# A change to a kernel

A Trainium2 kernel in Tile for eight cores. Each change is traced through the code before it is run; then its result is given, and at the end why.

## The inputs

From the reference program:

~~~python
kernel_name = 'mk_xattn_seq_d2_seqx_r2_5af85a'
~~~

The reference program's inputs, by name, type and shape, before any split over the cores:

~~~text
x: bfloat16 [16, 256, 512]
ctx_1024: bfloat16 [16, 256, 512]
L0_xattn_ln1_g: bfloat16 [512]
L0_xattn_ln1_b: bfloat16 [512]
L0_xattn_ln2_g: bfloat16 [512]
L0_xattn_ln2_b: bfloat16 [512]
L0_xattn_ln3_g: bfloat16 [512]
L0_xattn_ln3_b: bfloat16 [512]
L0_xattn_a1_wq: bfloat16 [512, 512]
L0_xattn_a1_wk: bfloat16 [512, 512]
L0_xattn_a1_wv: bfloat16 [512, 512]
L0_xattn_a1_wo: bfloat16 [512, 512]
L0_xattn_a1_bo: bfloat16 [512]
L0_xattn_a2_wq: bfloat16 [512, 512]
L0_xattn_a2_wk: bfloat16 [512, 512]
L0_xattn_a2_wv: bfloat16 [512, 512]
L0_xattn_a2_wo: bfloat16 [512, 512]
L0_xattn_a2_bo: bfloat16 [512]
L0_xattn_ff_w1: bfloat16 [512, 4096]
L0_xattn_ff_b1: bfloat16 [4096]
L0_xattn_ff_w2: bfloat16 [2048, 512]
L0_xattn_ff_b2: bfloat16 [512]
L0_xattn_d_q1: bfloat16 [1]
L0_xattn_d_k1: bfloat16 [1]
L0_xattn_d_v1: bfloat16 [1]
L0_xattn_d_w1: bfloat16 [1]
L0_xattn_d_q2: bfloat16 [1]
L0_xattn_d_k2: bfloat16 [1]
L0_xattn_d_v2: bfloat16 [1]
L0_xattn_d_w2: bfloat16 [1]
L1_xattn_ln1_w: bfloat16 [512]
L1_xattn_ln1_b: bfloat16 [512]
L1_xattn_ln2_w: bfloat16 [512]
L1_xattn_ln2_b: bfloat16 [512]
L1_xattn_Wq: bfloat16 [512, 512]
L1_xattn_bq: bfloat16 [512]
L1_xattn_Wk: bfloat16 [512, 512]
L1_xattn_bk: bfloat16 [512]
L1_xattn_Wv: bfloat16 [512, 512]
L1_xattn_bv: bfloat16 [512]
~~~

## The kernel

This version passes the check below.

~~~python
import concourse.tile as tile
from concourse import mybir
from concourse.masks import make_identity
from concourse.kernels.custom_comms.mesh import tile_mesh_allgather_device
F32 = mybir.dt.float32
BF = mybir.dt.bfloat16
F16 = mybir.dt.float16
I8 = mybir.dt.int8
A = mybir.AluOpType
AF = mybir.ActivationFunctionType
AX = mybir.AxisListType
D = 512
N = 256
NB = 2
SCALE0 = 32 ** -0.5
MAGIC = 1024.0
def input_shard_spec():
    s = ("core_a", "core_b", "hbm")
    return {"x": (s, None, None), "ctx_1024": (s, None, None)}
def kernel(tc, ins, outs):
    nc = tc.nc
    I = {k.replace("L0_xattn_", "a_").replace("L1_xattn_", "l_"): v for k, v in ins.items()}
    out = outs[0]
    with (
        tc.sbuf_pool(name="const", bufs=1) as cp,
        tc.sbuf_pool(name="work", bufs=2) as wp,
        tc.sbuf_pool(name="soft", bufs=3) as sp,
        tc.psum_pool(name="psS", bufs=2) as psS,
        tc.psum_pool(name="psM", bufs=2) as psM,
        tc.psum_pool(name="psA", bufs=1) as psA,
        tc.psum_pool(name="psT", bufs=1) as psT,
    ):
        def load_w(name, ncols=D, rows=D, tag=None):
            k = rows // 128
            t = cp.tile([128, k, ncols], BF, name=name, tag=tag or name)
            nc.sync.dma_start(out=t[:], in_=I[name][:, :].rearrange("(k p) n -> p k n", p=128))
            return t
        def load_T(ap, cols, name):
            t = cp.tile([128, D // 128, cols], BF, name=name)
            nc.sync.dma_start_transpose(t[:], ap)
            return t
        x0 = []
        for b in range(NB):
            t = cp.tile([128, 2, D], BF, name=f"x0_{b}")
            nc.sync.dma_start(out=t[:], in_=I["x"][b, :, :].rearrange("(t p) d -> p t d", p=128))
            x0.append(t)
        rows = ["a_ln1_g", "a_ln1_b", "a_ln2_g", "a_ln2_b", "a_ln3_g", "a_ln3_b",
                "l_ln1_w", "l_ln1_b", "l_ln2_w", "l_ln2_b", "l_bq", "l_bk"]
        prow = cp.tile([80, 128], BF, name="prow")
        for i, nme in enumerate(rows):
            nc.scalar.dma_start(out=prow[4 * i:4 * i + 4, :], in_=I[nme][:].rearrange("(c p) -> c p", p=128))
        nc.scalar.dma_start(out=prow[48:80, :], in_=I["a_ff_b1"][:].rearrange("(c p) -> c p", p=128))
        dn = ["a_d_q1", "a_d_k1", "a_d_v1", "a_d_w1", "a_d_q2", "a_d_k2", "a_d_v2", "a_d_w2"]
        drow = cp.tile([1, 8], BF, name="drow")
        for i, nme in enumerate(dn):
            nc.scalar.dma_start(out=drow[0:1, i:i + 1], in_=I[nme][None, :])
        wq1, wk1, wv1 = load_w("a_a1_wq"), load_w("a_a1_wk"), load_w("a_a1_wv")
        ctx0 = []
        for b in range(NB):
            t = cp.tile([128, 2, D], BF, name=f"ctx_{b}")
            nc.sync.dma_start(out=t[:], in_=I["ctx_1024"][b, :, :].rearrange("(t p) d -> p t d", p=128))
            ctx0.append(t)
        ctxT = load_T(I["ctx_1024"][:, :, :].rearrange("b n d -> (b n) d"), NB * N, "ctxT")
        wk2, wv2, wo1, wq2 = load_w("a_a2_wk"), load_w("a_a2_wv"), load_w("a_a1_wo"), load_w("a_a2_wq")
        wkL = load_T(I["l_Wk"][:, :], D, "wkL")
        wvL = load_T(I["l_Wv"][:, :], D, "wvL")
        wqL = load_T(I["l_Wq"][:, :], D, "wqL")
        wo2 = load_w("a_a2_wo")
        w1 = load_w("a_ff_w1", ncols=4096, tag="big")
        w2 = load_w("a_ff_w2", rows=2048)
        ident = cp.tile([128, 128], BF, name="ident")
        make_identity(nc, ident[:])
        ones1 = cp.tile([1, 128], BF, name="ones1")
        nc.vector.memset(ones1[:], 1.0)
        m1024 = cp.tile([128, 1], BF, name="m1024")
        nc.vector.memset(m1024[:], -MAGIC)
        mhalf = cp.tile([128, 2], F32, name="mhalf")
        nc.vector.memset(mhalf[:], -0.5)
        epsc = cp.tile([128, 2], F32, name="epsc")
        nc.vector.memset(epsc[:], 1e-5)
        pc_ps = psT.tile([128, 80], BF, name="tp")
        nc.tensor.transpose(pc_ps[:], prow[:], ident[0:80, 0:80])
        pc = cp.tile([128, 80], F32, name="pc")
        nc.vector.tensor_copy(pc[:], pc_ps[:])
        col = {nme: pc[:, 4 * i:4 * i + 4] for i, nme in enumerate(rows)}
        b1 = pc[:, 48:80]
        dps = psM.tile([128, 8], F32, name="mm")
        nc.tensor.matmul(dps[:], ones1[:], drow[:], start=True, stop=True)
        dd = cp.tile([128, 8], F32, name="dd")
        nc.vector.tensor_copy(dd[:], dps[:])
        dinv = cp.tile([128, 8], F32, name="dinv")
        nc.vector.reciprocal(dinv[:], dd[:])
        sc = cp.tile([128, 2], F32, name="sc")
        nsc = cp.tile([128, 2], F32, name="nsc")
        dwv = cp.tile([128, 2], F32, name="dwv")
        for i in range(2):
            o = 4 * i
            nc.vector.tensor_scalar(sc[:, i:i + 1], dd[:, o:o + 1], dd[:, o + 1:o + 2], SCALE0, A.mult, A.mult)
            nc.vector.tensor_scalar(nsc[:, i:i + 1], sc[:, i:i + 1], -1.0, None, A.mult)
            nc.vector.tensor_scalar(dwv[:, i:i + 1], dd[:, o + 2:o + 3], dd[:, o + 3:o + 4], None, A.mult)
        bc = {}
        for nme in ("a_a1_bo", "a_a2_bo", "a_ff_b2", "l_bv"):
            t = cp.tile([128, D], BF, name="bc_" + nme)
            nc.scalar.dma_start(out=t[:], in_=I[nme][None, :].to_broadcast([128, D]))
            bc[nme] = t
        def ln_T(xt, g, bb, name):
            st = wp.tile([128, 2, 6], F32, name="st")
            mv = wp.tile([128, 2, 2], F32, name="mv")
            rs = wp.tile([128, 2], F32, name="rs")
            for t in range(2):
                nc.vector.bn_stats(st[:, t, :], xt[:, t, :])
            for t in range(2):
                nc.vector.bn_aggr(mv[:, t, :], st[:, t, :])
            nc.gpsimd.tensor_tensor(rs[:], mv[:, :, 1], epsc[:], A.add)
            nc.gpsimd.tensor_tensor(rs[:], rs[:], mhalf[:], A.pow)
            hn = wp.tile([128, 2, D], BF, name="hn")
            for t in range(2):
                nc.vector.tensor_scalar(hn[:, t, :], xt[:, t, :], mv[:, t, 0:1], rs[:, t:t + 1], A.subtract, A.mult)
            ps = psT.tile([128, 4, N], BF, name="tp")
            hT = wp.tile([128, 4, N], BF, name=name, tag="hT", bufs=3)
            for c in range(4):
                for t in range(2):
                    nc.tensor.transpose(ps[:, c, t * 128:(t + 1) * 128], hn[:, t, c * 128:(c + 1) * 128], ident[:])
            for c in range(4):
                nc.vector.tensor_scalar(hT[:, c, :], ps[:, c, :], g[:, c:c + 1], bb[:, c:c + 1], A.mult, A.add)
            return hT
        def proj_T(hT, w, evac):
            for m2 in range(2):
                ps = psM.tile([128, 2, N], F32, name="mm")
                for mm in range(2):
                    m = 2 * m2 + mm
                    for k in range(4):
                        nc.tensor.matmul(ps[:, mm, :], w[:, k, m * 128:(m + 1) * 128], hT[:, k, :],
                                         start=(k == 0), stop=(k == 3))
                evac(m2, ps)
        def proj_N(hT, w, evac):
            for t in range(2):
                ps = psM.tile([128, D], F32, name="mm")
                for k in range(4):
                    nc.tensor.matmul(ps[:], hT[:, k, t * 128:(t + 1) * 128], w[:, k, :],
                                     start=(k == 0), stop=(k == 3))
                evac(t, ps)
        def quant_to(dst, dcol, eng):
            def f(i, ps):
                q8 = wp.tile([128, 512], I8, name="q8", bufs=4)
                src = ps[:] if len(ps.shape) == 2 else ps[:].rearrange("p a b -> p (a b)")
                if eng == "v":
                    nc.vector.tensor_scalar(q8[:], src, dinv[:, dcol:dcol + 1], None, A.mult)
                else:
                    nc.scalar.activation(q8[:], src, AF.Copy, scale=dinv[:, dcol:dcol + 1])
                nc.gpsimd.tensor_copy(dst(i), q8[:])
            return f
        def q_proj(hT, w, dcol, name, eng):
            qT = wp.tile([128, 4, N], BF, name=name, tag=name[0] + "T", bufs=3 if name[0] == "q" else 4)
            proj_T(hT, w, quant_to(lambda i: qT[:, 2 * i:2 * i + 2, :].rearrange("p a b -> p (a b)"), dcol, eng))
            return qT
        def v_proj(hT, w, dcol, name, eng):
            v = wp.tile([128, 2, D], BF, name=name, tag="v", bufs=4)
            proj_N(hT, w, quant_to(lambda i: v[:, i, :], dcol, eng))
            cps = psA.tile([128, 4], F32, name="ao")
            for g in range(4):
                for kt in range(2):
                    nc.tensor.matmul(cps[:, g:g + 1], v[:, kt, g * 128:(g + 1) * 128], m1024[:],
                                     start=(kt == 0), stop=(kt == 1))
            cb = wp.tile([128, 4], F32, name=name + "cb")
            nc.vector.tensor_copy(cb[:], cps[:])
            return v, cb
        def attn0(qT, kT, v, cb, li):
            aoT = wp.tile([128, 4, N], BF, name="aoT")
            for g in range(4):
                e = sp.tile([128, 2, 4, N], F16, name="e", bufs=2)
                sums = sp.tile([128, 2, 4], F32, name="sums")
                r = sp.tile([128, 2, 4], F32, name="r")
                for pr in range(2):
                    S = psS.tile([128, 2, 2, N], F32, name="S")
                    for qt in range(2):
                        for j in range(2):
                            ro = 32 * (2 * pr + j)
                            nc.tensor.matmul(S[:, j, qt, :], qT[ro:ro + 32, g, qt * 128:(qt + 1) * 128],
                                             kT[ro:ro + 32, g, :], start=True, stop=True)
                    mx = sp.tile([128, 2, 2], F32, name="mx")
                    nm = sp.tile([128, 2, 2], F32, name="nm")
                    nc.vector.tensor_reduce(mx[:], S[:], AX.X, A.max)
                    nc.gpsimd.tensor_scalar(nm[:], mx[:], nsc[:, li:li + 1], 0.0, A.mult, A.add)
                    for j in range(2):
                        for qt in range(2):
                            h = 2 * pr + j
                            nc.scalar.activation(e[:, qt, h, :], S[:, j, qt, :], AF.Exp, bias=nm[:, j, qt:qt + 1],
                                                 scale=sc[:, li:li + 1], accum_out=sums[:, qt, h:h + 1])
                nc.vector.tensor_scalar(r[:], sums[:], dd[:, 4 * li + 3:4 * li + 4], None, A.mult)
                nc.vector.reciprocal(r[:], r[:])
                P = sp.tile([128, 2, 4, N], F16, name="P", bufs=2)
                for qt in range(2):
                    for h in range(4):
                        nc.vector.tensor_scalar(P[:, qt, h, :], e[:, qt, h, :], r[:, qt, h:h + 1], MAGIC, A.mult, A.add)
                PT = sp.tile([128, 8, N], F16, name="PT", bufs=2)
                for qt in range(2):
                    flat = P[:, qt, :, :].rearrange("p a b -> p (a b)")
                    nc.vector.tensor_scalar(flat, flat, MAGIC + 255.0, None, A.min)
                    nc.sync.dma_start_transpose(PT[:, :, qt * 128:(qt + 1) * 128], flat)
                ao = psA.tile([128, N], F32, name="ao")
                for kt in range(2):
                    for h in range(4):
                        nc.tensor.matmul(ao[32 * h:32 * h + 32, :], v[:, kt, g * 128 + 32 * h:g * 128 + 32 * h + 32],
                                         PT[:, 2 * h + kt, :], start=(kt == 0), stop=(kt == 1),
                                         tile_position=(0, 32 * h))
                nc.vector.tensor_scalar(aoT[:, g, :], ao[:], cb[:, g:g + 1], dwv[:, li:li + 1], A.add, A.mult)
            return aoT
        def bias_res(xt, bname):
            xb = wp.tile([128, 2, D], F32, name="xb")
            for t in range(2):
                nc.gpsimd.tensor_tensor(xb[:, t, :], xt[:, t, :], bc[bname][:], A.add)
            return xb
        def o_proj(aoT, wo, xb, name):
            x1 = wp.tile([128, 2, D], F32, name=name, tag="xr", bufs=3)
            proj_N(aoT, wo, lambda t, ps: nc.vector.tensor_tensor(x1[:, t, :], ps[:], xb[:, t, :], A.add))
            return x1
        def ffn(hT, xb, name):
            act = wp.tile([128, 16, N], BF, name="act", bufs=1)
            for hc in range(16):
                ps = psM.tile([128, 2, N], F32, name="mm")
                for s in (1, 0):
                    for k in range(4):
                        o = s * 2048 + hc * 128
                        nc.tensor.matmul(ps[:, s, :], w1[:, k, o:o + 128], hT[:, k, :], start=(k == 0), stop=(k == 3))
                gl = wp.tile([128, N], BF, name="gl", bufs=4)
                nc.scalar.activation(gl[:], ps[:, 1, :], AF.Gelu, bias=b1[:, 16 + hc:17 + hc])
                nc.vector.scalar_tensor_tensor(act[:, hc, :], ps[:, 0, :], b1[:, hc:hc + 1], gl[:], A.add, A.mult)
            x3 = wp.tile([128, 2, D], F32, name=name, tag="xr", bufs=3)
            for t in range(2):
                ps = psM.tile([128, D], F32, name="mm")
                for hc in range(16):
                    nc.tensor.matmul(ps[:], act[:, hc, t * 128:(t + 1) * 128], w2[:, hc, :],
                                     start=(hc == 0), stop=(hc == 15))
                nc.vector.tensor_tensor(x3[:, t, :], ps[:], xb[:, t, :], A.add)
            return x3
        mine = cp.tile([128, NB, 2, D], BF, name="mine")
        def qk_L(hT, w, bcol, name):
            qT = wp.tile([128, 4, N], BF, name=name, tag=name[0] + "T", bufs=3 if name[0] == "q" else 4)
            def ev(i, ps):
                for mm in range(2):
                    m = 2 * i + mm
                    nc.vector.tensor_scalar(qT[:, m, :], ps[:, mm, :], bcol[:, m:m + 1], None, A.add)
            proj_T(hT, w, ev)
            return qT
        def v_L(hT, name):
            v = wp.tile([128, 2, D], BF, name=name, tag="v", bufs=4)
            proj_N(hT, wvL, lambda t, ps: nc.scalar.activation(v[:, t, :], ps[:], AF.Copy))
            return v
        def attnL(qT, kT, v, xb, b):
            for c in range(4):
                S = psS.tile([128, 2, 2, N], F32, name="S")
                for qt in range(2):
                    for j in range(2):
                        ro = 64 * j
                        nc.tensor.matmul(S[:, j, qt, :], qT[ro:ro + 64, c, qt * 128:(qt + 1) * 128],
                                         kT[ro:ro + 64, c, :], start=True, stop=True)
                mx = sp.tile([128, 2, 2], F32, name="mx")
                nm = sp.tile([128, 2, 2], F32, name="nm")
                nc.vector.tensor_reduce(mx[:], S[:], AX.X, A.max)
                nc.gpsimd.tensor_scalar(nm[:], mx[:], -0.125, 0.0, A.mult, A.add)
                e = sp.tile([128, 2, 2, N], BF, name="eL", tag="e", bufs=2)
                sums = sp.tile([128, 2, 2], F32, name="sumsL")
                r = sp.tile([128, 2, 2], F32, name="rL")
                for j in range(2):
                    for qt in range(2):
                        nc.scalar.activation(e[:, qt, j, :], S[:, j, qt, :], AF.Exp, bias=nm[:, j, qt:qt + 1],
                                             scale=0.125, accum_out=sums[:, qt, j:j + 1])
                nc.vector.reciprocal(r[:], sums[:])
                tp = psT.tile([128, 2, 2, N], BF, name="tp")
                for j in range(2):
                    for kt in range(2):
                        for qt in range(2):
                            nc.tensor.transpose(tp[:, j, kt, qt * 128:(qt + 1) * 128],
                                                e[:, qt, j, kt * 128:(kt + 1) * 128], ident[:])
                eT = sp.tile([128, 2, 2, N], BF, name="eT", tag="PT", bufs=2)
                nc.vector.tensor_copy(eT[:].rearrange("p a b c -> p (a b c)"), tp[:].rearrange("p a b c -> p (a b c)"))
                o = psA.tile([128, 2, 2, 64], F32, name="ao")
                for qt in range(2):
                    for j in range(2):
                        for kt in range(2):
                            h = 2 * c + j
                            nc.tensor.matmul(o[:, qt, j, :], eT[:, j, kt, qt * 128:(qt + 1) * 128],
                                             v[:, kt, h * 64:(h + 1) * 64], start=(kt == 0), stop=(kt == 1))
                for qt in range(2):
                    for j in range(2):
                        h = 2 * c + j
                        nc.vector.scalar_tensor_tensor(mine[:, b, qt, h * 64:(h + 1) * 64], o[:, qt, j, :],
                                                       r[:, qt, j:j + 1], xb[:, qt, h * 64:(h + 1) * 64],
                                                       A.mult, A.add)
        def pre1(b):
            hT = ln_T(x0[b], col["a_ln1_g"], col["a_ln1_b"], "h1T")
            qT = q_proj(hT, wq1, 0, "q1T", "v")
            kT = q_proj(hT, wk1, 1, "k1T", "a")
            v, cb = v_proj(hT, wv1, 2, "v1", "a")
            return qT, kT, v, cb
        def kv2(b):
            hT = ctxT[:, :, b * N:(b + 1) * N]
            kT = q_proj(hT, wk2, 5, "k2T", "v")
            v, cb = v_proj(hT, wv2, 6, "v2", "a")
            return kT, v, cb
        def kvL(b):
            hT = ln_T(ctx0[b], col["l_ln2_w"], col["l_ln2_b"], "hcT")
            return qk_L(hT, wkL, col["l_bk"], "kLT"), v_L(hT, "vL")
        a1 = [None] * 2
        p1 = [None] * 2
        k2 = [None] * 2
        kl = [None] * 2
        q2 = [None] * 2
        x1 = [None] * 2
        a2 = [None] * 2
        x2 = [None] * 2
        def post1(b):
            x1[b] = o_proj(a1[b], wo1, bias_res(x0[b], "a_a1_bo"), "x1")
            hT = ln_T(x1[b], col["a_ln2_g"], col["a_ln2_b"], "h2T")
            q2[b] = q_proj(hT, wq2, 4, "q2T", "v")
        def post2(b):
            x2[b] = o_proj(a2[b], wo2, bias_res(x1[b], "a_a2_bo"), "x2")
            return ln_T(x2[b], col["a_ln3_g"], col["a_ln3_b"], "h3T")
        p1[0] = pre1(0)
        a1[0] = attn0(*p1[0], 0)
        p1[1] = pre1(1)
        k2[0] = kv2(0)
        k2[1] = kv2(1)
        a1[1] = attn0(*p1[1], 0)
        post1(0)
        kl[0] = kvL(0)
        kl[1] = kvL(1)
        a2[0] = attn0(q2[0], *k2[0], 1)
        post1(1)
        a2[1] = attn0(q2[1], *k2[1], 1)
        x3 = [None] * 2
        for b in range(2):
            h3 = post2(b)
            x3[b] = ffn(h3, bias_res(x2[b], "a_ff_b2"), "x3")
        for b in range(2):
            hT = ln_T(x3[b], col["l_ln1_w"], col["l_ln1_b"], "hLT")
            qT = qk_L(hT, wqL, col["l_bq"], "qLT")
            attnL(qT, *kl[b], bias_res(x3[b], "l_bv"), b)
        every = cp.tile([128, 8, NB * 2 * D], BF, name="every", tag="big")
        tile_mesh_allgather_device(tc, every[:], mine[:].rearrange("p b t d -> p (b t d)"), "R p f -> S p R f",
                                   replica_groups=[list(range(8))])
        for t in range(4):
            nc.sync.dma_start(
                out=out[:, :, :].rearrange("(r b) (t p) d -> p r (b t) d", r=8, t=2)[:, :, t, :],
                in_=every[:].rearrange("p r (t d) -> p r t d", t=4)[:, :, t, :])
~~~

## The check

Each version is built for the chip and then run in the instruction-level simulator with its race detector on. The run must end, and the outputs must be finite and agree with the reference within bounds. A version can fail by a data race, a semaphore race, a deadlock, NaN or inf, wrong values, a read of memory that it has not written, or a refusal by the build. The simulator fills memory that was never written with NaN and refuses most reads of bytes that still belong to an earlier tile. Tile gives a tile its slot at its first write; tiles of one tag take their slots in the order in which the code first writes them, while other ready work may be reordered; a deadlock over slots is found when the kernel is built.

## Change 1, to the kernel above

~~~diff
--- before.py
+++ after.py
@@ -6,6 +6,7 @@
 BF = mybir.dt.bfloat16
 F16 = mybir.dt.float16
 I8 = mybir.dt.int8
+I32 = mybir.dt.int32
 A = mybir.AluOpType
 AF = mybir.ActivationFunctionType
 AX = mybir.AxisListType
@@ -35,39 +36,56 @@
             t = cp.tile([128, k, ncols], BF, name=name, tag=tag or name)
             nc.sync.dma_start(out=t[:], in_=I[name][:, :].rearrange("(k p) n -> p k n", p=128))
             return t
-        def load_T(ap, cols, name):
-            t = cp.tile([128, D // 128, cols], BF, name=name)
+        def load_T(ap, cols, name, tag=None):
+            t = cp.tile([128, D // 128, cols], BF, name=name, tag=tag or name)
             nc.sync.dma_start_transpose(t[:], ap)
             return t
-        x0 = []
-        for b in range(NB):
-            t = cp.tile([128, 2, D], BF, name=f"x0_{b}")
-            nc.sync.dma_start(out=t[:], in_=I["x"][b, :, :].rearrange("(t p) d -> p t d", p=128))
-            x0.append(t)
-        rows = ["a_ln1_g", "a_ln1_b", "a_ln2_g", "a_ln2_b", "a_ln3_g", "a_ln3_b",
+        x0 = [cp.tile([128, 2, D], BF, name=f"x0_{b}") for b in range(NB)]
+        def load_x(b):
+            nc.sync.dma_start(out=x0[b][:], in_=I["x"][b, :, :].rearrange("(t p) d -> p t d", p=128))
+        early = ["a_ln1_g", "a_ln1_b"]
+        rows = ["a_ln2_g", "a_ln2_b", "a_ln3_g", "a_ln3_b",
                 "l_ln1_w", "l_ln1_b", "l_ln2_w", "l_ln2_b", "l_bq", "l_bk"]
-        prow = cp.tile([80, 128], BF, name="prow")
+        dn = ["a_d_q1", "a_d_k1", "a_d_v1", "a_d_w1", "a_d_q2", "a_d_k2", "a_d_v2", "a_d_w2"]
+        prow0 = cp.tile([8, 128], BF, name="prow0")
+        prow = cp.tile([72, 128], BF, name="prow")
+        drow = cp.tile([1, 8], BF, name="drow")
+        load_x(0)
+        for i, nme in enumerate(early):
+            nc.scalar.dma_start(out=prow0[4 * i:4 * i + 4, :], in_=I[nme][:].rearrange("(c p) -> c p", p=128))
+        wq1 = load_w("a_a1_wq")
+        load_x(1)
+        for i, nme in enumerate(dn):
+            nc.gpsimd.dma_start(out=drow[0:1, i:i + 1], in_=I[nme][None, :])
+        wk1, wv1 = load_w("a_a1_wk"), load_w("a_a1_wv")
         for i, nme in enumerate(rows):
-            nc.scalar.dma_start(out=prow[4 * i:4 * i + 4, :], in_=I[nme][:].rearrange("(c p) -> c p", p=128))
-        nc.scalar.dma_start(out=prow[48:80, :], in_=I["a_ff_b1"][:].rearrange("(c p) -> c p", p=128))
-        dn = ["a_d_q1", "a_d_k1", "a_d_v1", "a_d_w1", "a_d_q2", "a_d_k2", "a_d_v2", "a_d_w2"]
-        drow = cp.tile([1, 8], BF, name="drow")
-        for i, nme in enumerate(dn):
-            nc.scalar.dma_start(out=drow[0:1, i:i + 1], in_=I[nme][None, :])
-        wq1, wk1, wv1 = load_w("a_a1_wq"), load_w("a_a1_wk"), load_w("a_a1_wv")
+            nc.gpsimd.dma_start(out=prow[4 * i:4 * i + 4, :], in_=I[nme][:].rearrange("(c p) -> c p", p=128))
+        nc.gpsimd.dma_start(out=prow[40:72, :], in_=I["a_ff_b1"][:].rearrange("(c p) -> c p", p=128))
+        ctxT = load_T(I["ctx_1024"][:, :, :].rearrange("b n d -> (b n) d"), NB * N, "ctxT")
+        wk2, wv2 = load_w("a_a2_wk"), load_w("a_a2_wv")
+        bc = {}
+        for nme in ("a_a1_bo", "a_a2_bo", "a_ff_b2", "l_bv"):
+            t = cp.tile([128, D], BF, name="bc_" + nme)
+            nc.gpsimd.dma_start(out=t[:], in_=I[nme][None, :].to_broadcast([128, D]))
+            bc[nme] = t
+        wo1, wq2 = load_w("a_a1_wo"), load_w("a_a2_wq")
+        wkL = load_T(I["l_Wk"][:, :], D, "wkL")
+        wvL = load_T(I["l_Wv"][:, :], D, "wvL")
         ctx0 = []
         for b in range(NB):
             t = cp.tile([128, 2, D], BF, name=f"ctx_{b}")
             nc.sync.dma_start(out=t[:], in_=I["ctx_1024"][b, :, :].rearrange("(t p) d -> p t d", p=128))
             ctx0.append(t)
-        ctxT = load_T(I["ctx_1024"][:, :, :].rearrange("b n d -> (b n) d"), NB * N, "ctxT")
-        wk2, wv2, wo1, wq2 = load_w("a_a2_wk"), load_w("a_a2_wv"), load_w("a_a1_wo"), load_w("a_a2_wq")
-        wkL = load_T(I["l_Wk"][:, :], D, "wkL")
-        wvL = load_T(I["l_Wv"][:, :], D, "wvL")
-        wqL = load_T(I["l_Wq"][:, :], D, "wqL")
-        wo2 = load_w("a_a2_wo")
-        w1 = load_w("a_ff_w1", ncols=4096, tag="big")
-        w2 = load_w("a_ff_w2", rows=2048)
+        w1 = []
+        for i in range(2):
+            t = cp.tile([128, 2, 4096], BF, name=f"w1_{i}", tag=f"big{i}")
+            nc.sync.dma_start(out=t[:], in_=I["a_ff_w1"][256 * i:256 * i + 256, :].rearrange("(k p) n -> p k n", p=128))
+            w1.append(t)
+        w2 = [cp.tile([128, 4, D], BF, name=f"w2_{i}", tag=f"w2_{i}" if i else "a_a1_wv") for i in range(4)]
+        def load_w2(i):
+            nc.sync.dma_start(out=w2[i][:], in_=I["a_ff_w2"][512 * i:512 * i + 512, :].rearrange("(k p) n -> p k n", p=128))
+        for i in range(1, 4):
+            load_w2(i)
         ident = cp.tile([128, 128], BF, name="ident")
         make_identity(nc, ident[:])
         ones1 = cp.tile([1, 128], BF, name="ones1")
@@ -78,12 +96,18 @@
         nc.vector.memset(mhalf[:], -0.5)
         epsc = cp.tile([128, 2], F32, name="epsc")
         nc.vector.memset(epsc[:], 1e-5)
-        pc_ps = psT.tile([128, 80], BF, name="tp")
-        nc.tensor.transpose(pc_ps[:], prow[:], ident[0:80, 0:80])
-        pc = cp.tile([128, 80], F32, name="pc")
-        nc.vector.tensor_copy(pc[:], pc_ps[:])
-        col = {nme: pc[:, 4 * i:4 * i + 4] for i, nme in enumerate(rows)}
-        b1 = pc[:, 48:80]
+        pc0_ps = psT.tile([128, 8], BF, name="tp")
+        nc.tensor.transpose(pc0_ps[:], prow0[:], ident[0:8, 0:8])
+        pc0 = cp.tile([128, 8], F32, name="pc0")
+        nc.vector.tensor_copy(pc0[:], pc0_ps[:])
+        pc = cp.tile([128, 72], F32, name="pc")
+        col = {nme: pc0[:, 4 * i:4 * i + 4] for i, nme in enumerate(early)}
+        col.update({nme: pc[:, 4 * i:4 * i + 4] for i, nme in enumerate(rows)})
+        b1 = pc[:, 40:72]
+        def late_params():
+            pc_ps = psT.tile([128, 72], BF, name="tp")
+            nc.tensor.transpose(pc_ps[:], prow[:], ident[0:72, 0:72])
+            nc.vector.tensor_copy(pc[:], pc_ps[:])
         dps = psM.tile([128, 8], F32, name="mm")
         nc.tensor.matmul(dps[:], ones1[:], drow[:], start=True, stop=True)
         dd = cp.tile([128, 8], F32, name="dd")
@@ -98,12 +122,20 @@
             nc.vector.tensor_scalar(sc[:, i:i + 1], dd[:, o:o + 1], dd[:, o + 1:o + 2], SCALE0, A.mult, A.mult)
             nc.vector.tensor_scalar(nsc[:, i:i + 1], sc[:, i:i + 1], -1.0, None, A.mult)
             nc.vector.tensor_scalar(dwv[:, i:i + 1], dd[:, o + 2:o + 3], dd[:, o + 3:o + 4], None, A.mult)
-        bc = {}
-        for nme in ("a_a1_bo", "a_a2_bo", "a_ff_b2", "l_bv"):
-            t = cp.tile([128, D], BF, name="bc_" + nme)
-            nc.scalar.dma_start(out=t[:], in_=I[nme][None, :].to_broadcast([128, D]))
-            bc[nme] = t
-        def ln_T(xt, g, bb, name):
+        fl = cp.tile([128, 8], F32, name="fl")
+        for i in range(2):
+            nc.vector.tensor_scalar(fl[:, 2 * i:2 * i + 1], sc[:, i:i + 1], nsc[:, i:i + 1], 32.0 * 128 * 128, A.max, A.mult)
+            nc.vector.tensor_scalar(fl[:, 2 * i:2 * i + 1], fl[:, 2 * i:2 * i + 1], 60.0, None, A.is_le)
+            nc.vector.tensor_scalar(fl[:, 2 * i + 1:2 * i + 2], dd[:, 4 * i + 3:4 * i + 4], 254.5, 1.0, A.mult, A.is_ge)
+        nc.vector.tensor_tensor(fl[:, 4:6], fl[:, 0:2], fl[:, 2:4], A.mult)
+        fi = cp.tile([128, 1], I32, name="fi")
+        nc.vector.tensor_tensor(fi[:], fl[:, 4:5], fl[:, 5:6], A.mult)
+        def sreg(name, ap):
+            r = nc.scalar.alloc_register(name)
+            nc.scalar.reg_load(r, ap.bitcast(I32))
+            return r
+        rsc = [sreg(f"rsc{i}", sc[0:1, i:i + 1]) for i in range(2)]
+        def ln_T(xt, g, bb, name, hT=None):
             st = wp.tile([128, 2, 6], F32, name="st")
             mv = wp.tile([128, 2, 2], F32, name="mv")
             rs = wp.tile([128, 2], F32, name="rs")
@@ -117,7 +149,8 @@
             for t in range(2):
                 nc.vector.tensor_scalar(hn[:, t, :], xt[:, t, :], mv[:, t, 0:1], rs[:, t:t + 1], A.subtract, A.mult)
             ps = psT.tile([128, 4, N], BF, name="tp")
-            hT = wp.tile([128, 4, N], BF, name=name, tag="hT", bufs=3)
+            if hT is None:
+                hT = wp.tile([128, 4, N], BF, name=name, tag="hT", bufs=2)
             for c in range(4):
                 for t in range(2):
                     nc.tensor.transpose(ps[:, c, t * 128:(t + 1) * 128], hn[:, t, c * 128:(c + 1) * 128], ident[:])
@@ -151,7 +184,7 @@
                 nc.gpsimd.tensor_copy(dst(i), q8[:])
             return f
         def q_proj(hT, w, dcol, name, eng):
-            qT = wp.tile([128, 4, N], BF, name=name, tag=name[0] + "T", bufs=3 if name[0] == "q" else 4)
+            qT = wp.tile([128, 4, N], BF, name=name, tag=name[0] + "T", bufs=4)
             proj_T(hT, w, quant_to(lambda i: qT[:, 2 * i:2 * i + 2, :].rearrange("p a b -> p (a b)"), dcol, eng))
             return qT
         def v_proj(hT, w, dcol, name, eng):
@@ -165,10 +198,10 @@
             cb = wp.tile([128, 4], F32, name=name + "cb")
             nc.vector.tensor_copy(cb[:], cps[:])
             return v, cb
-        def attn0(qT, kT, v, cb, li):
+        def attn0(qT, kT, v, cb, li, fast):
             aoT = wp.tile([128, 4, N], BF, name="aoT")
             for g in range(4):
-                e = sp.tile([128, 2, 4, N], F16, name="e", bufs=2)
+                e = sp.tile([128, 2, 4, N], BF if fast else F16, name="e", bufs=3)
                 sums = sp.tile([128, 2, 4], F32, name="sums")
                 r = sp.tile([128, 2, 4], F32, name="r")
                 for pr in range(2):
@@ -178,25 +211,30 @@
                             ro = 32 * (2 * pr + j)
                             nc.tensor.matmul(S[:, j, qt, :], qT[ro:ro + 32, g, qt * 128:(qt + 1) * 128],
                                              kT[ro:ro + 32, g, :], start=True, stop=True)
-                    mx = sp.tile([128, 2, 2], F32, name="mx")
-                    nm = sp.tile([128, 2, 2], F32, name="nm")
-                    nc.vector.tensor_reduce(mx[:], S[:], AX.X, A.max)
-                    nc.gpsimd.tensor_scalar(nm[:], mx[:], nsc[:, li:li + 1], 0.0, A.mult, A.add)
+                    if not fast:
+                        mx = sp.tile([128, 2, 2], F32, name="mx")
+                        nm = sp.tile([128, 2, 2], F32, name="nm")
+                        nc.vector.tensor_reduce(mx[:], S[:], AX.X, A.max)
+                        nc.vector.tensor_scalar(nm[:], mx[:], nsc[:, li:li + 1], None, A.mult)
                     for j in range(2):
                         for qt in range(2):
                             h = 2 * pr + j
-                            nc.scalar.activation(e[:, qt, h, :], S[:, j, qt, :], AF.Exp, bias=nm[:, j, qt:qt + 1],
-                                                 scale=sc[:, li:li + 1], accum_out=sums[:, qt, h:h + 1])
+                            if fast:
+                                nc.scalar.activation(e[:, qt, h, :], S[:, j, qt, :], AF.Exp, scale=rsc[li],
+                                                     accum_out=sums[:, qt, h:h + 1])
+                            else:
+                                nc.scalar.activation(e[:, qt, h, :], S[:, j, qt, :], AF.Exp, bias=nm[:, j, qt:qt + 1],
+                                                     scale=sc[:, li:li + 1], accum_out=sums[:, qt, h:h + 1])
                 nc.vector.tensor_scalar(r[:], sums[:], dd[:, 4 * li + 3:4 * li + 4], None, A.mult)
                 nc.vector.reciprocal(r[:], r[:])
                 P = sp.tile([128, 2, 4, N], F16, name="P", bufs=2)
+                PT = sp.tile([128, 8, N], F16, name="PT", bufs=3)
                 for qt in range(2):
                     for h in range(4):
                         nc.vector.tensor_scalar(P[:, qt, h, :], e[:, qt, h, :], r[:, qt, h:h + 1], MAGIC, A.mult, A.add)
-                PT = sp.tile([128, 8, N], F16, name="PT", bufs=2)
-                for qt in range(2):
                     flat = P[:, qt, :, :].rearrange("p a b -> p (a b)")
-                    nc.vector.tensor_scalar(flat, flat, MAGIC + 255.0, None, A.min)
+                    if not fast:
+                        nc.vector.tensor_scalar(flat, flat, MAGIC + 255.0, MAGIC, A.min, A.max)
                     nc.sync.dma_start_transpose(PT[:, :, qt * 128:(qt + 1) * 128], flat)
                 ao = psA.tile([128, N], F32, name="ao")
                 for kt in range(2):
@@ -206,45 +244,43 @@
                                          tile_position=(0, 32 * h))
                 nc.vector.tensor_scalar(aoT[:, g, :], ao[:], cb[:, g:g + 1], dwv[:, li:li + 1], A.add, A.mult)
             return aoT
-        def bias_res(xt, bname):
-            xb = wp.tile([128, 2, D], F32, name="xb")
+        def bias_res(xt, bname, xb):
             for t in range(2):
                 nc.gpsimd.tensor_tensor(xb[:, t, :], xt[:, t, :], bc[bname][:], A.add)
             return xb
-        def o_proj(aoT, wo, xb, name):
-            x1 = wp.tile([128, 2, D], F32, name=name, tag="xr", bufs=3)
-            proj_N(aoT, wo, lambda t, ps: nc.vector.tensor_tensor(x1[:, t, :], ps[:], xb[:, t, :], A.add))
-            return x1
-        def ffn(hT, xb, name):
-            act = wp.tile([128, 16, N], BF, name="act", bufs=1)
+        def o_proj(aoT, wo, x1):
+            proj_N(aoT, wo, lambda t, ps: nc.vector.tensor_tensor(x1[:, t, :], ps[:], x1[:, t, :], A.add))
+        def ffn_up(hT, b):
+            act = [sp.tile([128, 8, N], BF, name=f"act{b}{i}", tag="eP"[b], bufs=(3, 2)[b]) for i in range(2)]
             for hc in range(16):
                 ps = psM.tile([128, 2, N], F32, name="mm")
                 for s in (1, 0):
                     for k in range(4):
                         o = s * 2048 + hc * 128
-                        nc.tensor.matmul(ps[:, s, :], w1[:, k, o:o + 128], hT[:, k, :], start=(k == 0), stop=(k == 3))
+                        nc.tensor.matmul(ps[:, s, :], w1[k // 2][:, k % 2, o:o + 128], hT[:, k, :],
+                                         start=(k == 0), stop=(k == 3))
                 gl = wp.tile([128, N], BF, name="gl", bufs=4)
                 nc.scalar.activation(gl[:], ps[:, 1, :], AF.Gelu, bias=b1[:, 16 + hc:17 + hc])
-                nc.vector.scalar_tensor_tensor(act[:, hc, :], ps[:, 0, :], b1[:, hc:hc + 1], gl[:], A.add, A.mult)
-            x3 = wp.tile([128, 2, D], F32, name=name, tag="xr", bufs=3)
+                nc.vector.scalar_tensor_tensor(act[hc // 8][:, hc % 8, :], ps[:, 0, :], b1[:, hc:hc + 1], gl[:], A.add, A.mult)
+            return act
+        def ffn_down(act, x3):
             for t in range(2):
                 ps = psM.tile([128, D], F32, name="mm")
                 for hc in range(16):
-                    nc.tensor.matmul(ps[:], act[:, hc, t * 128:(t + 1) * 128], w2[:, hc, :],
+                    nc.tensor.matmul(ps[:], act[hc // 8][:, hc % 8, t * 128:(t + 1) * 128], w2[hc // 4][:, hc % 4, :],
                                      start=(hc == 0), stop=(hc == 15))
-                nc.vector.tensor_tensor(x3[:, t, :], ps[:], xb[:, t, :], A.add)
-            return x3
-        mine = cp.tile([128, NB, 2, D], BF, name="mine")
-        def qk_L(hT, w, bcol, name):
-            qT = wp.tile([128, 4, N], BF, name=name, tag=name[0] + "T", bufs=3 if name[0] == "q" else 4)
+                nc.vector.tensor_tensor(x3[:, t, :], ps[:], x3[:, t, :], A.add)
+        mine = [cp.tile([128, 2, D], BF, name=f"mine{b}", tag=f"x0_{b}") for b in range(NB)]
+        def qk_L(hT, w, bcol, name, qT=None):
+            if qT is None:
+                qT = wp.tile([128, 4, N], BF, name=name, tag=name[0] + "T", bufs=4)
             def ev(i, ps):
                 for mm in range(2):
                     m = 2 * i + mm
                     nc.vector.tensor_scalar(qT[:, m, :], ps[:, mm, :], bcol[:, m:m + 1], None, A.add)
             proj_T(hT, w, ev)
             return qT
-        def v_L(hT, name):
-            v = wp.tile([128, 2, D], BF, name=name, tag="v", bufs=4)
+        def v_L(hT, v):
             proj_N(hT, wvL, lambda t, ps: nc.scalar.activation(v[:, t, :], ps[:], AF.Copy))
             return v
         def attnL(qT, kT, v, xb, b):
@@ -258,8 +294,8 @@
                 mx = sp.tile([128, 2, 2], F32, name="mx")
                 nm = sp.tile([128, 2, 2], F32, name="nm")
                 nc.vector.tensor_reduce(mx[:], S[:], AX.X, A.max)
-                nc.gpsimd.tensor_scalar(nm[:], mx[:], -0.125, 0.0, A.mult, A.add)
-                e = sp.tile([128, 2, 2, N], BF, name="eL", tag="e", bufs=2)
+                nc.vector.tensor_scalar(nm[:], mx[:], -0.125, None, A.mult)
+                e = sp.tile([128, 2, 2, N], BF, name="eL", tag="PT", bufs=3)
                 sums = sp.tile([128, 2, 2], F32, name="sumsL")
                 r = sp.tile([128, 2, 2], F32, name="rL")
                 for j in range(2):
@@ -273,7 +309,7 @@
                         for qt in range(2):
                             nc.tensor.transpose(tp[:, j, kt, qt * 128:(qt + 1) * 128],
                                                 e[:, qt, j, kt * 128:(kt + 1) * 128], ident[:])
-                eT = sp.tile([128, 2, 2, N], BF, name="eT", tag="PT", bufs=2)
+                eT = sp.tile([128, 2, 2, N], BF, name="eT", bufs=2)
                 nc.vector.tensor_copy(eT[:].rearrange("p a b c -> p (a b c)"), tp[:].rearrange("p a b c -> p (a b c)"))
                 o = psA.tile([128, 2, 2, 64], F32, name="ao")
                 for qt in range(2):
@@ -285,7 +321,7 @@
                 for qt in range(2):
                     for j in range(2):
                         h = 2 * c + j
-                        nc.vector.scalar_tensor_tensor(mine[:, b, qt, h * 64:(h + 1) * 64], o[:, qt, j, :],
+                        nc.vector.scalar_tensor_tensor(mine[b][:, qt, h * 64:(h + 1) * 64], o[:, qt, j, :],
                                                        r[:, qt, j:j + 1], xb[:, qt, h * 64:(h + 1) * 64],
                                                        A.mult, A.add)
         def pre1(b):
@@ -301,46 +337,62 @@
             return kT, v, cb
         def kvL(b):
             hT = ln_T(ctx0[b], col["l_ln2_w"], col["l_ln2_b"], "hcT")
-            return qk_L(hT, wkL, col["l_bk"], "kLT"), v_L(hT, "vL")
+            qk_L(hT, wkL, col["l_bk"], "kLT", kl[b][0])
+            v_L(hT, kl[b][1])
         a1 = [None] * 2
         p1 = [None] * 2
         k2 = [None] * 2
-        kl = [None] * 2
+        kl = [(cp.tile([128, 4, N], BF, name=f"kLT{b}"), cp.tile([128, 2, D], BF, name=f"vL{b}")) for b in range(NB)]
         q2 = [None] * 2
         x1 = [None] * 2
         a2 = [None] * 2
-        x2 = [None] * 2
+        x2 = [cp.tile([128, 2, D], F32, name=f"x2_{b}") for b in range(NB)]
         def post1(b):
-            x1[b] = o_proj(a1[b], wo1, bias_res(x0[b], "a_a1_bo"), "x1")
+            x1[b] = wp.tile([128, 2, D], F32, name="x1")
+            bias_res(x0[b], "a_a1_bo", x1[b])
+            o_proj(a1[b], wo1, x1[b])
             hT = ln_T(x1[b], col["a_ln2_g"], col["a_ln2_b"], "h2T")
             q2[b] = q_proj(hT, wq2, 4, "q2T", "v")
         def post2(b):
-            x2[b] = o_proj(a2[b], wo2, bias_res(x1[b], "a_a2_bo"), "x2")
-            return ln_T(x2[b], col["a_ln3_g"], col["a_ln3_b"], "h3T")
+            bias_res(x1[b], "a_a2_bo", x2[b])
+            o_proj(a2[b], wo2, x2[b])
+            ln_T(x2[b], col["a_ln3_g"], col["a_ln3_b"], "h3T", h3[b])
+        h3 = [cp.tile([128, 4, N], BF, name=f"h3T{b}") for b in range(NB)]
         p1[0] = pre1(0)
-        a1[0] = attn0(*p1[0], 0)
+        late_params()
+        flag = nc.values_load(fi[0:1, 0:1], min_val=0, max_val=1)
         p1[1] = pre1(1)
-        k2[0] = kv2(0)
-        k2[1] = kv2(1)
-        a1[1] = attn0(*p1[1], 0)
-        post1(0)
-        kl[0] = kvL(0)
-        kl[1] = kvL(1)
-        a2[0] = attn0(q2[0], *k2[0], 1)
-        post1(1)
-        a2[1] = attn0(q2[1], *k2[1], 1)
-        x3 = [None] * 2
+        def arm(fast):
+            for b in range(2):
+                a1[b] = attn0(*p1[b], 0, fast)
+                k2[b] = kv2(b)
+                post1(b)
+            for b in range(2):
+                kvL(b)
+            for b in range(2):
+                a2[b] = attn0(q2[b], *k2[b], 1, fast)
+                post2(b)
+        wqL = load_T(I["l_Wq"][:, :], D, "wqL", tag="a_a1_wq")
+        wo2 = load_w("a_a2_wo", tag="a_a1_wk")
+        load_w2(0)
+        with tc.If(flag == 1) as cmp:
+            arm(True)
+        with cmp.Else():
+            arm(False)
         for b in range(2):
-            h3 = post2(b)
-            x3[b] = ffn(h3, bias_res(x2[b], "a_ff_b2"), "x3")
+            bias_res(x2[b], "a_ff_b2", x2[b])
+        act = [ffn_up(h3[b], b) for b in range(2)]
         for b in range(2):
-            hT = ln_T(x3[b], col["l_ln1_w"], col["l_ln1_b"], "hLT")
+            ffn_down(act[b], x2[b])
+        for b in range(2):
+            hT = ln_T(x2[b], col["l_ln1_w"], col["l_ln1_b"], "hLT")
+            bias_res(x2[b], "l_bv", x2[b])
             qT = qk_L(hT, wqL, col["l_bq"], "qLT")
-            attnL(qT, *kl[b], bias_res(x3[b], "l_bv"), b)
-        every = cp.tile([128, 8, NB * 2 * D], BF, name="every", tag="big")
-        tile_mesh_allgather_device(tc, every[:], mine[:].rearrange("p b t d -> p (b t d)"), "R p f -> S p R f",
-                                   replica_groups=[list(range(8))])
-        for t in range(4):
-            nc.sync.dma_start(
-                out=out[:, :, :].rearrange("(r b) (t p) d -> p r (b t) d", r=8, t=2)[:, :, t, :],
-                in_=every[:].rearrange("p r (t d) -> p r t d", t=4)[:, :, t, :])
+            attnL(qT, *kl[b], x2[b], b)
+            every = cp.tile([128, 8, 2 * D], BF, name=f"every{b}", tag=f"big{b}")
+            tile_mesh_allgather_device(tc, every[:], mine[b][:].rearrange("p t d -> p (t d)"), "R p f -> S p R f",
+                                       replica_groups=[list(range(8))])
+            for t in range(2):
+                nc.sync.dma_start(
+                    out=out[:, :, :].rearrange("(r b) (t p) d -> p r (b t) d", r=8, t=2)[:, :, 2 * b + t, :],
+                    in_=every[:].rearrange("p r (t d) -> p r t d", t=2)[:, :, t, :])
~~~

### Trace

**1. The hunks in order.**
- `I32` is a new dtype name.
- `load_T` gains a tag.
- `x0` tiles are made first and filled by `load_x`. `prow` splits into `prow0` [8,128] and `prow` [72,128]. Small loads move to the gpsimd queue.
- `w1` becomes two [128,2,4096] tiles under `big0` and `big1`. `w2` becomes four tiles, with `w2[0]` under tag `a_a1_wv`.
- `pc` splits into `pc0` and `pc`, and `late_params` fills the second.
- `fl`, `fi` and the ACT registers `rsc` are new.
- `hT` drops to 2 slots and `qT` grows to 4.
- `attn0` gains `fast`, a third `e` slot and a third `PT` slot.
- Residuals now run in place in `x1` and `x2`.
- `act` borrows tags `e` and `P`. `mine` borrows `x0_b`. `eL` borrows `PT`, and `eT` has its own tag.
- `attn0`, `kv2`, `post1`, `kvL` and `post2` move into `tc.If`/`cmp.Else`. The gather runs once per `b`.

**2. Parameter columns.** Does every column land where it is read? `early` fills `prow0` rows 0–3 and 4–7, transposed with `ident[0:8, 0:8]`. `rows` has ten names, so rows 0–39, then `a_ff_b1` at 40–71, and `b1 = pc[:, 40:72]`. `b1[:, 16 + hc:17 + hc]` at hc = 15 is column 31, the last. `pre1` uses only `a_ln1_*`, which sit in `pc0`; every other column is first read inside `arm`, after `late_params()`. The transposes write 8 and 72 two-byte elements, both even and contiguous, so the pairwise PSUM write described by the Trainium skill (PSUM) does no harm.

**3. Borrowed weight slots.** `wq1`, `wk1` and `wv1` are last read in `pre1(1)`. `wqL`, `wo2` and `load_w2(0)` are first written after that call in the code, each 4×512×2 = 4096 bytes, the size of the old tile. `w2[0]` is declared early, but a slot is taken at first write, so the early declaration holds nothing. Nothing later asks for the old weights in either arm.

**4. Slots across the two arms.** `p1` holds 2 `qT`, 2 `kT`, 2 `v` and 2 `v1cb` until the Else arm has read them.
- Each arm writes `k2T` twice and `v2` twice: 2 + 2 = 4, with bufs 4.
- `q2T` twice likewise gives 4, which the old bufs of 3 could not have held.
- `v2cb` has 2 slots and `x1` has 2 for `x1[0]` and `x1[1]`, both live until `post2`.
- `aoT`: a1[0] is consumed in `post1(0)` before a1[1] is written, and 2 slots suffice.
- `hT` with 2: each is used up by its own projections.

The arm-local tiles die inside their arm, so the Else arm finds the same slots free. `x2`, `h3` and `kl` outlive the arms, but they are single-slot `cp` tiles with their own names, and both arms write them whole: `kl` four chunks, `h3` four chunks, `x2` both t. No wait without a releaser appears.

**5. Rotating `e`, `P`, `PT`.** `e` is 2×4×256×2 = 4096 bytes in BF or F16, and `act0*` is 8×256×2 = 4096. act0 takes 2 of 3 `e` slots and act1 takes 2 of 2 `P` slots; neither tag is written afterwards. `eL` needs 2048 of a 4096-byte `PT` slot and is gone after its PE transposes; `eT` has two slots of its own.

**6. Space.** Large `cp` tiles:
- x0 4096; three first weights 12288; ctxT 4096; wk2 and wv2 8192.
- bc 4096; wo1 and wq2 8192; wkL and wvL 8192; ctx 4096.
- w1 32768; w2[1..3] 12288; kl 8192; x2 8192; h3 4096.

These make 118784. `wp`: hn 4096, hT 4096, q8 2048, qT, kT and v 8192 each, aoT 4096, gl 2048, x1 8192, in all 49152. `sp`: e 12288, P 8192, PT 12288, eT 4096, in all 36864. The sum is 204800.

The small tiles: prow0, prow, ident and ones1 at 256 each are 1024; pc is 288; some twelve others in `cp` padded to 32 bytes are about 400; `wp` small about 600; `sp` small 18×32 = 576. That gives about 207700 of about 212,800. The same method gives the former code 208896 plus slightly smaller extras, so the new layout is lower by nearly 4 KiB. PSUM stays at 4 + 2 + 1 + 1 = 8 banks.

**7. The fast flag.** Columns 0 and 2 of `fl` hold |sc|·32·128·128 ≤ 60; columns 1 and 3 hold dw·254.5 ≥ 1. `fl[:, 4:6]` is columns 0:2 times 2:4, then 4 times 5 into `fi` as 0 or 1. All columns are written before being read; columns 6 and 7 are never touched. With int8 magnitudes up to 128 over 32 terms, the exponent stays within ±60, so exp is at most about 1e26, finite in fp32 and bf16. The sum is at least 256·e^-60, so the reciprocal is finite.

**8. Missing clamp and bf16 `e`.** p/dw ≤ 254.5; bf16 rounding adds at most about 0.4%, at most one step near 255. P is 1024 plus an integer in F16, whose step there is 1, and `cb` still removes 1024. Bf16 `e` can flip a value lying near a half step, a small noise. The slow arm's added lower clamp at 1024 changes nothing for nonnegative values.

**9. Register scale.** `scale=rsc[li]` passes an ACT register holding the fp32 bits of `sc[0:1, i]`, loaded after `sc` is written. All partitions of `sc` are equal, since `drow` was broadcast by a ones matmul. Does the instruction accept a register? The Trainium skill (ScalarE) names immediates and pointer operands; it does not say whether the immediate may come from a register. This stays open as a possible refusal. The register is loaded on the same engine that uses it.

**10. In-place residuals.** `x1 = bo + x0`, then ps + x1 elementwise with identical access. `h3` is normalised inside `post2` before `a_ff_b2` is added to `x2`. `ffn_down` then adds, `ln_T` reads, and only then is `l_bv` added. That matches the former arithmetic, and the gpsimd and vector orders come from tracked read and write dependences.

**11. Two gathers.** `every0` needs `big0`, free after both `ffn_up` calls; `mine[b]` needs `x0_b`, last read in `post1`. Shapes: 8×2×512×2 = 16384 bytes, equal to half of w1. Output index 2b+t covers 0, 1, then 2, 3. A remote write beside a crossbar transpose would be the hang listed by the Trainium skill (Debugging hangs), but `attnL` transposes on the PE and all DMA transposes lie before the end of the arms. The gather's own semaphores are in unprinted code.

**12. Weighing.** No certain fault was met. The open risks are the register as activation scale (H) and two gather calls in unseen code (C or D), then numerical noise (F). The riskiest new access is the Else arm's reuse of `kT`, `v` and `qT`, closed by `bufs=4`. A pass is forecast.

Verdict before the run: it passes the check (chance of passing: 75 in 100).

### Result

The version passed the check.

## Why change 1 passed

A near version deadlocked:

~~~text
concourse.bass_interp.DeadlockException: Deadlock detected!
Tile q2T_745 (needed by I-757, InstTensorCopy from kernel.py::183) is waiting for a slot of tag 'qT' of pool 'work' (bufs=2); all of that tag's slots are held by q1T_266, q1T_386.
If the tiles on a line above must be live at the same time, raise bufs= for their tag or give some of them another tag.
Core 0, ins I-1057, InstTensorCopy from kernel.py::183 deadlocked waiting for instruction I-757, InstTensorCopy from kernel.py::183 to start in instruction I-1057
Core 0, ins I-1069, InstTensorCopy from kernel.py::183 deadlocked waiting for instruction I-757, InstTensorCopy from kernel.py::183 to start in instruction I-1069
[cut]
~~~

From that version to this one (the hunks that bear on the fault; 5 others are left out):

~~~diff
--- before.py
+++ after.py
@@ -184,5 +185,5 @@
             return f
         def q_proj(hT, w, dcol, name, eng):
-            qT = wp.tile([128, 4, N], BF, name=name, tag=name[0] + "T", bufs=2 if name[0] == "q" else 4)
+            qT = wp.tile([128, 4, N], BF, name=name, tag=name[0] + "T", bufs=4)
             proj_T(hT, w, quant_to(lambda i: qT[:, 2 * i:2 * i + 2, :].rearrange("p a b -> p (a b)"), dcol, eng))
             return qT
@@ -274,10 +270,9 @@
                     nc.tensor.matmul(ps[:], act[hc // 8][:, hc % 8, t * 128:(t + 1) * 128], w2[hc // 4][:, hc % 4, :],
                                      start=(hc == 0), stop=(hc == 15))
-                nc.vector.tensor_tensor(x3[:, t, :], ps[:], xb[:, t, :], A.add)
-            return x3
+                nc.vector.tensor_tensor(x3[:, t, :], ps[:], x3[:, t, :], A.add)
         mine = [cp.tile([128, 2, D], BF, name=f"mine{b}", tag=f"x0_{b}") for b in range(NB)]
         def qk_L(hT, w, bcol, name, qT=None):
             if qT is None:
-                qT = wp.tile([128, 4, N], BF, name=name, tag=name[0] + "T", bufs=2 if name[0] == "q" else 4)
+                qT = wp.tile([128, 4, N], BF, name=name, tag=name[0] + "T", bufs=4)
             def ev(i, ps):
                 for mm in range(2):
~~~

The place most likely to break is tag `qT`. `p1[0]` and `p1[1]` are made before `tc.If`, and both arms read them. While `arm(True)` is laid out, the two `q1T` tiles cannot be released, because the `attn0` calls of `arm(False)` still read them. The same arm runs `post1(0)` and `post1(1)` before either `a2[b] = attn0(q2[b], ...)`, so two `q2T` tiles are live as well: 2 + 2 = 4. The line `name=name, tag=name[0] + "T", bufs=4` gives exactly four.

The near version has `bufs=2 if name[0] == "q" else 4`. Its message says that `q2T_745`, needed by I-757, a tensor copy (the `nc.gpsimd.tensor_copy(dst(i), q8[:])` of `quant_to`), waits for a slot of `qT` held by `q1T_266` and `q1T_386`. It is likely the first `q2T` of the first arm. `qk_L` shares the tag and takes the same bufs. With three slots the second `q2T` would wait until `attn0(q2[0], ...)`, later in the code, releases the first; whether the scheduler would run that work ahead is not shown (not run).

The rule comes from the message and the code: tiles live at the same time need that many slots, and a tile read in both arms stays live through the first. `kT` and `v` also need 2 + 2 and have 4. The near failure arises at build, so nothing reaches a chip.

The trace in hindsight. The forecast was right. Step 4 decided it, counting two `q1T` plus two `q2T` against bufs 4 and noting that the Else arm still reads `p1`; step 12 names that line.

Step 4's remark that "the old bufs of 3 could not have held" four tiles holds in code order; no run shows that three slots would deadlock.

Step 2 is wrong that every other column "is first read inside `arm`". The `l_ln1_w`, `l_ln1_b` and `l_bq` columns and `b1` are first read after the arms. They too come after `late_params()`, so the conclusion stands.

Step 6 has a false number: "`wp` small about 600". The tiles `st` (64 padded), `mv`, `rs`, `v1cb` and `v2cb` (32 each), two slots apiece, make 384. The sum is then 204800 + 1024 + 288 + 384 + 384 + 576 = 207456, not "about 207700"; it still fits in about 212,800.

Step 9 was left open; the pass settles for the checker that an ACT register is accepted as `scale`, and nothing about the chip. Steps 11 and 12 rested on the gather's unprinted code; the run shows two calls raise no race or deadlock there.

To carry over. When work moves into `tc.If`/`cmp.Else` arms, count for each tag the tiles made before the branch and read in both arms as live through the first arm, and add those the arm itself keeps alive; a `bufs` that reaches that sum has a slot for each of them.
